# Peeling the first trips of the tile loops and shifting semaphore counts so that no wait is for zero

A Trainium2 kernel in raw Bass, reviewed for correctness before it was run.

## The reference

~~~python
import numpy as np
import jax
import jax.numpy as jnp
def _softmax(x, axis=-1):
    return jax.nn.softmax(x, axis=axis)
def _gelu(x):
    return jax.nn.gelu(x, approximate=True)
def _silu(x):
    return jax.nn.silu(x)
def _sigmoid(x):
    return jax.nn.sigmoid(x)
def _layernorm(x, axis=-1, eps=1e-05):
    m = jnp.mean(x, axis=axis, keepdims=True)
    v = jnp.var(x, axis=axis, keepdims=True)
    return (x - m) / jnp.sqrt(v + eps)
def _scatter_add(tgt, idx, src, axis=0):
    return tgt.at[idx].add(src)
def _segment_sum(src, seg, n):
    return jax.ops.segment_sum(src, seg, n)
kernel_name = 'mk_gps_d1_gnn_r8_d618f6'
def setup_inputs(seed: int=0):
    np.random.seed(seed)
    _w = jnp.asarray
    def _rec_inputs():
        import jax
        import jax.numpy as jnp
        _gk = jax.random.key(seed)
        x = -0.0003713 + 1 * jax.random.normal(jax.random.fold_in(_gk, 1), (6250, 256), jnp.float32)
        src = jax.random.randint(jax.random.fold_in(_gk, 2), (200000,), 0, 6250, jnp.int32)
        dst = jnp.minimum((6250 * jax.random.uniform(jax.random.fold_in(_gk, 3), (200000,)) ** 2.0).astype(jnp.int32), 49999)
        _o = jnp.argsort(dst, stable=True)
        src = src[_o]
        dst = dst[_o]
        edge_weight = jax.random.uniform(jax.random.fold_in(_gk, 12), (200000,), jnp.float32, 0.0, 0.999999)
        return (x, src, dst, edge_weight)
    x, src, dst, edge_weight = _rec_inputs()
    def _L0_gnn_setup():
        import jax, jax.numpy as jnp
        import numpy as np
        N_NODES = 6250
        N_EDGES = 100000
        D_IN = 256
        D_OUT = 256
        key = jax.random.key(seed)
        ks = jax.random.split(key, 7)
        stdv = 1.0 / np.sqrt(D_OUT)
        x = jax.random.normal(ks[0], (N_NODES, D_IN), dtype=jnp.float32)
        edge_src = jax.random.randint(ks[1], (N_EDGES,), 0, N_NODES, dtype=jnp.int32)
        edge_dst = jax.random.randint(ks[2], (N_EDGES,), 0, N_NODES, dtype=jnp.int32)
        edge_weight = jax.random.uniform(ks[3], (N_EDGES,), dtype=jnp.float32)
        W_self = jax.random.uniform(ks[4], (D_IN, D_OUT), minval=-stdv, maxval=stdv, dtype=jnp.float32)
        W_neighbor = jax.random.uniform(ks[5], (D_IN, D_OUT), minval=-stdv, maxval=stdv, dtype=jnp.float32)
        bias = jax.random.uniform(ks[6], (D_OUT,), minval=-stdv, maxval=stdv, dtype=jnp.float32)
        return {'x': x, 'edge_src': edge_src, 'edge_dst': edge_dst, 'edge_weight': edge_weight, 'W_self': W_self, 'W_neighbor': W_neighbor, 'bias': bias}
    _L0_gnn_all = _L0_gnn_setup()
    _L0_gnn_in = {k: v for k, v in _L0_gnn_all.items() if k in ('W_self', 'W_neighbor', 'bias')}
    del _L0_gnn_all
    def _L0_mix_setup():
        import jax, jax.numpy as jnp
        import numpy as np
        HEADS, DIM_HEAD = (8, 64)
        EPS = 1e-05
        def instance_norm(t):
            mu = jnp.mean(t, axis=-1, keepdims=True)
            var = jnp.mean((t - mu) ** 2, axis=-1, keepdims=True)
            return (t - mu) * jax.lax.rsqrt(var + EPS)
        key = jax.random.key(seed)
        k1, k2, k3, k4 = jax.random.split(key, 4)
        B, N, D = (8, 1024, 256)
        inner = HEADS * DIM_HEAD
        x = jax.random.normal(k1, (B, N, D), jnp.float32)
        w_qkv = jax.random.normal(k2, (3 * inner, D), jnp.float32) / np.sqrt(D).astype(np.float32)
        w_out = jax.random.normal(k3, (D, inner), jnp.float32) / np.sqrt(inner).astype(np.float32)
        b_out = 0.01 * jax.random.normal(k4, (D,), jnp.float32)
        return {'x': x, 'w_qkv': w_qkv, 'w_out': w_out, 'b_out': b_out}
    _L0_mix_all = _L0_mix_setup()
    _L0_mix_in = {k: v for k, v in _L0_mix_all.items() if k in ('w_qkv', 'w_out', 'b_out')}
    del _L0_mix_all
    def _L0_ffn_setup():
        import jax, jax.numpy as jnp
        import numpy as np
        B, S, D, H, E, K = (8, 1024, 256, 1024, 8, 2)
        key = jax.random.key(seed)
        ks = jax.random.split(key, 7)
        s_in = 1.0 / np.sqrt(D)
        s_hid = 1.0 / np.sqrt(H)
        return {'x': jax.random.normal(ks[0], (B, S, D), dtype=jnp.float32), 'Wg': jax.random.uniform(ks[1], (E, D), jnp.float32, -s_in, s_in), 'bg': jax.random.uniform(ks[2], (E,), jnp.float32, -s_in, s_in), 'W1': jax.random.uniform(ks[3], (E, H, D), jnp.float32, -s_in, s_in), 'b1': jax.random.uniform(ks[4], (E, H), jnp.float32, -s_in, s_in), 'W2': jax.random.uniform(ks[5], (E, D, H), jnp.float32, -s_hid, s_hid), 'b2': jax.random.uniform(ks[6], (E, D), jnp.float32, -s_hid, s_hid)}
    _L0_ffn_all = _L0_ffn_setup()
    _L0_ffn_in = {k: v for k, v in _L0_ffn_all.items() if k in ('Wg', 'bg', 'W1', 'b1', 'W2', 'b2')}
    del _L0_ffn_all
    return {'x': x, 'src': src, 'dst': dst, 'edge_weight': edge_weight, 'L0_gnn_W_self': _L0_gnn_in['W_self'], 'L0_gnn_W_neighbor': _L0_gnn_in['W_neighbor'], 'L0_gnn_bias': _L0_gnn_in['bias'], 'L0_mix_w_qkv': _L0_mix_in['w_qkv'], 'L0_mix_w_out': _L0_mix_in['w_out'], 'L0_mix_b_out': _L0_mix_in['b_out'], 'L0_ffn_Wg': _L0_ffn_in['Wg'], 'L0_ffn_bg': _L0_ffn_in['bg'], 'L0_ffn_W1': _L0_ffn_in['W1'], 'L0_ffn_b1': _L0_ffn_in['b1'], 'L0_ffn_W2': _L0_ffn_in['W2'], 'L0_ffn_b2': _L0_ffn_in['b2']}
def reference(x, src, dst, edge_weight, L0_gnn_W_self, L0_gnn_W_neighbor, L0_gnn_bias, L0_mix_w_qkv, L0_mix_w_out, L0_mix_b_out, L0_ffn_Wg, L0_ffn_bg, L0_ffn_W1, L0_ffn_b1, L0_ffn_W2, L0_ffn_b2):
    import jax
    import jax.numpy as jnp
    def _L0_gnn_ref(x, edge_src, edge_dst, edge_weight, W_self, W_neighbor, bias):
        import jax, jax.numpy as jnp
        import numpy as np
        N_NODES = 6250
        N_EDGES = 100000
        D_IN = 256
        D_OUT = 256
        act_self = x @ W_self
        support = x @ W_neighbor
        gathered = support[edge_src] * edge_weight[:, None]
        act_neighbor = jax.ops.segment_sum(gathered, edge_dst, num_segments=N_NODES)
        return act_self + act_neighbor + bias
    def _L0_mix_ref(x, w_qkv, w_out, b_out):
        import jax, jax.numpy as jnp
        import numpy as np
        HEADS, DIM_HEAD = (8, 64)
        EPS = 1e-05
        def instance_norm(t):
            mu = jnp.mean(t, axis=-1, keepdims=True)
            var = jnp.mean((t - mu) ** 2, axis=-1, keepdims=True)
            return (t - mu) * jax.lax.rsqrt(var + EPS)
        B, N, _ = x.shape
        H, Dh = (HEADS, DIM_HEAD)
        qkv = jnp.einsum('bnd,ed->bne', x, w_qkv)
        q, k, v = jnp.split(qkv, 3, axis=-1)
        def to_heads(t):
            return t.reshape(B, N, H, Dh).transpose(0, 2, 1, 3)
        q, k, v = (to_heads(q), to_heads(k), to_heads(v))
        k = instance_norm(k)
        v = instance_norm(v)
        dots = jnp.einsum('bhnd,bhne->bhde', k, v)
        out = jnp.einsum('bhnd,bhde->bhne', q, dots) / N
        out = out.transpose(0, 2, 1, 3).reshape(B, N, H * Dh)
        return jnp.einsum('bne,de->bnd', out, w_out) + b_out
    def _L0_ffn_ref(x, Wg, bg, W1, b1, W2, b2):
        import jax, jax.numpy as jnp
        import numpy as np
        B, S, D, H, E, K = (8, 1024, 256, 1024, 8, 2)
        gate_scores = jnp.einsum('bsd,ed->bse', x, Wg) + bg
        topk_scores, topk_idx = jax.lax.top_k(gate_scores, K)
        topk_probs = jax.nn.softmax(topk_scores, axis=-1)
        combine = jnp.sum(topk_probs[..., None] * jax.nn.one_hot(topk_idx, E, dtype=x.dtype), axis=-2)
        out = jnp.zeros_like(x)
        for e in range(E):
            h = jax.nn.relu(jnp.einsum('bsd,hd->bsh', x, W1[e]) + b1[e])
            y = jnp.einsum('bsh,dh->bsd', h, W2[e]) + b2[e]
            out = out + combine[..., e:e + 1] * y
        return out
    xn = _layernorm(x, axis=-1)
    x = x + _L0_gnn_ref(xn, src, dst, edge_weight, L0_gnn_W_self, L0_gnn_W_neighbor, L0_gnn_bias) + _L0_mix_ref(xn[None], L0_mix_w_qkv, L0_mix_w_out, L0_mix_b_out)[0]
    x = x + _L0_ffn_ref(_layernorm(x, axis=-1)[None], L0_ffn_Wg, L0_ffn_bg, L0_ffn_W1, L0_ffn_b1, L0_ffn_W2, L0_ffn_b2)[0]
    return x
_drawn_inputs = setup_inputs
def setup_inputs(seed=0):
    import zlib
    import numpy as np
    out = dict(_drawn_inputs(seed))
    spreads = {}
    factors = {'L0_gnn_bias': 3.005,
     'L0_mix_b_out': 8.0,
     'L0_ffn_bg': 3.778,
     'L0_ffn_b1': 8.0,
     'L0_ffn_b2': 8.0}
    for name, (base, spread) in spreads.items():
        noise = np.random.default_rng([zlib.crc32(name.encode()), seed]).standard_normal(out[name].shape)
        drawn = base * np.exp(spread * noise) if base else spread * noise
        out[name] = jnp.asarray(drawn.astype(out[name].dtype))
    for name, factor in factors.items():
        out[name] = (out[name] * factor).astype(out[name].dtype)
    return out
~~~

## The kernel before

This version passed the check below.

Parts that the change does not touch are left out, as marked.

~~~python
import numpy as np
import concourse.bass as bass
from concourse import mybir
from contextlib import ExitStack
F32 = mybir.dt.float32
I32 = mybir.dt.int32
ALU = mybir.AluOpType
ACT = mybir.ActivationFunctionType
AX = mybir.AxisListType
P = 128
NODES = 6250
TILES = -(-NODES // P)
ROWS = TILES * P
D = 256
KD = D // P
EDGES = 200000
GT = 8
RING = 4
GROUPS = RING * -(-EDGES // (P * GT * RING))
ECOLS = GROUPS * GT
HEADS, DH = 8, 64
INNER = HEADS * DH
PAIRS = INNER // P
E, H = 8, 1024
HJ = H // P
TOPK = 2
SLOT_TILES = 2 * -(-((ROWS * TOPK + E * (P - 1)) // P) // 2)
LEAST_TILES = ROWS * TOPK // P
EPS = 1e-5
assert TILES % 2 == 1
HALF = TILES // 2
def doublings(n):
    s = 1
    while s < n:
        yield s
        s *= 2
class Arena:
    def __init__(self, tensor):
        self.tensor, self.at = tensor, 0
    def take(self, *shape, dtype=F32):
        n = int(np.prod(shape))
        view = self.tensor[:, self.at:self.at + n]
        self.at += n
        if dtype != F32:
            view = view.bitcast(dtype)
        if len(shape) == 2:
            view = view.rearrange("p (a b) -> p a b", a=shape[0])
        elif len(shape) == 3:
            view = view.rearrange("p (a b c) -> p a b c", a=shape[0], b=shape[1])
        return view
class Tile:
    def __init__(self, t, s, uses):
        self.t, self.s, self.uses = t, s, uses
def over_tiles(eng, body):
    with eng.Fori(0, HALF) as i:
        body(Tile(i * 2, 0, i))
        body(Tile(i * 2 + 1, 1, i))
    body(Tile(TILES - 1, 0, HALF))
def over_tiles_lagged(eng, head, both, tail):
    head(Tile(0, 0, 0))
    with eng.Fori(0, HALF) as i:
        both(Tile(i * 2 + 1, 1, i), Tile(i * 2, 0, i))
        both(Tile(i * 2 + 2, 0, i + 1), Tile(i * 2 + 1, 1, i))
    tail(Tile(TILES - 1, 0, HALF))
class Steps:
    def __init__(self, eng, s):
        self.eng, self.s, self.n = eng, s, 0
    def __call__(self, ins):
        ins.then_inc(self.s, 1)
        self.n += 1
        self.eng.wait_ge(self.s, self.n)
def graph_layer(nc, x, src, dst, ew, w_self, w_nb, gnn_bias, w_q, w_kv, w_o, b_out, w_g, b_g, w_1, b_1, w_2, b_2, out):
    ctx = ExitStack()
    with ctx:
        def sb(name, shape, dt=F32):
            return ctx.enter_context(nc.sbuf_tensor(name, shape, dt))
        def ps(name, cols):
            return ctx.enter_context(nc.psum_tensor(name, [P, cols], F32))
        def sem(name):
            return ctx.enter_context(nc.semaphore(name))
        support_d = nc.dram_tensor("support_d", (ROWS, D), F32).ap()
        xnT_d = nc.dram_tensor("xnT_d", (TILES, P, D), F32).ap()
        x1_d = nc.dram_tensor("x1_d", (ROWS, D), F32).ap()
        xslot_d = nc.dram_tensor("xslot_d", (SLOT_TILES * P, D), F32).ap()
        yslot_d = nc.dram_tensor("yslot_d", (SLOT_TILES * P, D), F32).ap()
        rows = lambda t: t.rearrange("(t p) d -> p t d", p=P)
        ident = sb("ident", [P, P])
        iota = sb("iota", [P, P])
        ones = sb("ones", [P, P])
        before = sb("before", [P, P])
# ... lines 91 to 106 left out
        posx = sb("posx", [P, 2, TOPK], I32)
        ttab = sb("ttab", [1, 1 + SLOT_TILES], I32)
        wg = sb("wg", [P, KD, E])
        bg = sb("bg", [P, E])
# ... lines 111 to 120 left out
        G = early.take(RING, GT, D)
        S = early.take(GT, P)
# ... lines 123 to 127 left out
        mtot = early.take(KD, D)
        sq = early.take(2 * INNER)
        kvn = early.take(2 * INNER)
        dots = early.take(PAIRS, P)
        dwo = early.take(PAIRS, D)
        idxs = early.take(RING, GT, dtype=I32)
        wm = early.take(GT)
        kvs = early.take(3, 2 * HEADS)
        xk = early.take(KD, P)
        wmean = early.take(KD, 2 * HEADS)
        gmin = early.take(GROUPS)
        gmax = early.take(GROUPS)
        gcol = early.take(4)
        grow = early.take(6, GROUPS)
        zrow = early.take(7, D)
        assert early.at <= big.shape[1], early.at
        GH = GROUPS // 2
        psA = [ps(f"psA{i}", 512) for i in range(2)]
        psB = [ps(f"psB{i}", 512) for i in range(2)]
        psC = [ps(f"psC{i}", 512) for i in range(2)]
        psD = ps("psD", 512)
        psE = ps("psE", 512)
        passed = sem("passed")
        def wait_apart(eng, *waits):
            for w, v in waits:
                eng.wait_ge(w, v)
            eng.sem_inc(passed, 1)
        def within(v, low, high):
            return nc.s_assert_within(v, low, high, skip_runtime_bounds_check_because="it follows from the tables")
        def flat(v):
            return v.rearrange("p k n -> p (k n)")
        def per_head(v):
            return v.rearrange("p (h e) -> p h e", e=DH)
        def moments(step):
            me, ve, mo, vo = (st[:, :, i] for i in (1, 2, 4, 5))
            step(nc.vector.tensor_tensor(tmpa, me, mo, ALU.add))
            step(nc.vector.tensor_scalar(mean, tmpa, 0.5, None, ALU.mult))
            step(nc.vector.tensor_tensor(tmpb, me, mo, ALU.subtract))
            step(nc.vector.tensor_tensor(tmpa, tmpb, tmpb, ALU.mult))
            step(nc.vector.tensor_scalar(tmpb, tmpa, 0.25, None, ALU.mult))
            step(nc.vector.tensor_tensor(tmpa, ve, vo, ALU.add))
            step(nc.vector.scalar_tensor_tensor(out=var, in0=tmpa, scalar=1.0 / D, in1=tmpb, op0=ALU.mult, op1=ALU.add))
        x_in = [sem(f"x_in{c}") for c in range(7)]
        e_in, w_in, b_in = sem("e_in"), sem("w_in"), sem("b_in")
        k_done = sem("k_done")
        v1, v1b, v1c = sem("v1"), sem("v1b"), sem("v1c")
        stats1, std1 = sem("stats1"), sem("std1")
        rng_cols, rng_T, rng_red, rng_row = sem("rng_cols"), sem("rng_T"), sem("rng_red"), sem("rng_row")
        zeroed, xs_zero = sem("zeroed"), sem("xs_zero")
        xn_ready, xn_read, xT_ready = sem("xn_ready"), sem("xn_read"), sem("xT_ready")
        sup_mm, sup_ready = sem("sup_mm"), sem("sup_ready")
        xT_out = [sem(f"xT_out{s}") for s in range(2)]
        sup_out = [sem(f"sup_out{s}") for s in range(2)]
        with nc.Block() as block:
            @block.sync
            def _(sp):
# ... lines 184 to 188 left out
                xz = rows(xslot_d)
                zs = list(range(0, SLOT_TILES, 7))
                for z in zs:
                    n = min(7, SLOT_TILES - z)
                    sp.dma_start(xz[:, z:z + n, :], zrow[:, 0:n, :]).then_inc(xs_zero, 16)
                for z in range(LEAST_TILES, SLOT_TILES, 7):
                    n = min(7, SLOT_TILES - z)
                    sp.dma_start(rows(yslot_d)[:, z:z + n, :], zrow[:, 0:n, :]).then_inc(xs_zero, 16)
                    zs.append(z)
# ... lines 198 to 205 left out
                for o in (xT_out, sup_out):
                    sp.wait_ge(o[0], 16 * (HALF + 1))
                    sp.wait_ge(o[1], 16 * HALF)
            @block.gpsimd
            def _(pool):
# ... lines 211 to 226 left out
            @block.scalar
            def _(act):
                act.dma_start(bias[:, :], gnn_bias.partition_broadcast(P)).then_inc(b_in, 16)
                act.dma_start(bias2[:, :], b_out.partition_broadcast(P)).then_inc(b_in, 16)
                act.sem_inc(xT_ready, 2)
                act.wait_ge(k_done, 10)
                act.wait_ge(stats1, 1)
                nc.scalar.activation(std, var, ACT.Sqrt, bias=epsc[:, :], scale=1.0).then_inc(std1, 1)
                def evacuate(c):
                    wait_apart(act,
                               (xn_read, c.t + 3),
                               (xT_out[c.s], c.uses * 16),
                               (sup_mm, c.t + 1))
                    nc.scalar.activation(flat(xT[:, c.s, :, :]), psA[c.s][:, 0:D], ACT.Copy).then_inc(xT_ready, 1)
                over_tiles(act, evacuate)
            @block.vector
            def _(dve):
# ... lines 244 to 277 left out
                for c in range(7):
                    dve.wait_ge(x_in[c], 16)
                    with dve.Fori(7 * c, 7 * c + 7) as t:
                        nc.vector.bn_stats(st[:, t, :], acc[:, t, :]).then_inc(v1b, 1)
                dve.wait_ge(v1b, TILES)
# ... lines 283 to 292 left out
                def take_support(c):
                    wait_apart(dve,
                               (sup_mm, c.t + 3),
                               (sup_out[c.s], c.uses * 16))
                    nc.vector.tensor_copy(sup[:, c.s, :], psB[c.s][:, 0:D]).then_inc(sup_ready, 1)
                def both(c, b):
                    norm(c)
                    take_support(b)
                over_tiles_lagged(dve, norm, both, take_support)
            @block.tensor
            def _(pe):
# ... lines 304 to 312 left out
                for q in range(4):
                    last = nc.tensor.matmul(psB[1][0:1, q * GH:(q + 1) * GH], gcol[0:GH, q:q + 1],
                                            ident[0:GH, 0:GH], start=True, stop=True)
                last.then_inc(rng_row, 1)
                pe.wait_ge(w_in, 16)
# ... lines 318 to 324 left out
                def support(c):
                    pe.wait_ge(xT_ready, c.t + 3)
                    pe.wait_ge(sup_ready, c.t + 1)
                    for k in range(KD):
                        last = nc.tensor.matmul(psB[c.s][:, 0:D], xT[:, c.s, k, :], wn[:, k, :],
                                                start=(k == 0), stop=(k == KD - 1))
                    last.then_inc(sup_mm, 1)
                def both(c, b):
                    turn(c)
                    support(b)
                over_tiles_lagged(pe, turn, both, support)
        ed_in, kw_in, xk_in = sem("ed_in"), sem("kw_in"), sem("xk_in")
        idx_ready = sem("idx_ready")
        gathered = [sem(f"gathered{s}") for s in range(RING)]
        group_used = sem("group_used")
        v2, v2k, wm_ready, s_ready, s_used, ps_free = (sem(n) for n in (
            "v2", "v2k", "wm_ready", "s_ready", "s_used", "ps_free"))
        kv_w, kv_mm, kv_sq, kv_std, kvn_ready, dots_mm, dots_added = (sem(n) for n in (
            "kv_w", "kv_mm", "kv_sq", "kv_std", "kvn_ready", "dots_mm", "dots_added"))
        with nc.Block() as block:
            @block.sync
            def _(sp):
                sp.dma_start(srcs, src).then_inc(ed_in, 16)
                sp.dma_start(wts, ew).then_inc(ed_in, 16)
                sp.dma_start(wkv, w_kv.rearrange("(k p) d -> p k d", p=P)).then_inc(kw_in, 16)
                with sp.Fori(0, TILES) as i:
                    sp.wait_ge(kv_mm, i)
                    sp.dma_start(flat(xk), xnT_d[bass.ds(i, 1), :, :].rearrange("a p d -> (a p) d")).then_inc(xk_in, 16)
                sp.wait_ge(xk_in, 16 * TILES)
            @block.gpsimd
            def _(pool):
                pool.wait_ge(ed_in, 32)
                with pool.Fori(0, GROUPS // RING) as i:
                    for s in range(RING):
                        g = i * RING + s
                        wait_apart(pool, (group_used, g + 1))
                        nc.gpsimd.tensor_copy(idxs[:, s, :], srcs[:, bass.ds(g * GT, GT)]).then_inc(idx_ready, 1)
                        wait_apart(pool, (idx_ready, g + 1))
                        for t in range(GT):
                            nc.gpsimd.indirect_dma_start(
                                out=G[:, s, t, :], out_offset=None, in_=support_d,
                                in_offset=bass.IndirectOffsetOnAxis(ap=idxs[:, s, t:t + 1], axis=0),
                            ).then_inc(gathered[s], 16)
            @block.scalar
            def _(act):
                with act.Fori(0, TILES) as i:
                    wait_apart(act,
                               (kv_mm, i + 1),
                               (v2k, i * 2))
                    for c in range(2):
                        nc.scalar.activation(sq[:, c * INNER:(c + 1) * INNER], psA[c][:, :], ACT.Square).then_inc(kv_sq, 1)
                    act.wait_ge(v2k, i * 2 + 1)
                    nc.scalar.activation(kvs[:, 1, :], kvs[:, 0, :], ACT.Sqrt, bias=epsc[:, :],
                                         scale=1.0 / DH).then_inc(kv_std, 1)
            @block.vector
            def _(dve):
                step = Steps(dve, v2)
                dve.sem_inc(group_used, RING)
                dve.sem_inc(s_used, GT)
                dve.wait_ge(kw_in, 16)
                for k in range(KD):
                    w = per_head(wkv[:, k, :])
                    step(nc.vector.tensor_reduce(wmean[:, k, :], w, AX.X, ALU.add))
                    step(nc.vector.tensor_scalar(wmean[:, k, :], wmean[:, k, :], 1.0 / DH, None, ALU.mult))
                    step(nc.vector.tensor_tensor(w, w, wmean[:, k, :].unsqueeze(2).to_broadcast([P, 2 * HEADS, DH]),
                                                 ALU.subtract))
                step(nc.vector.memset(dots, 0.0))
                dve.sem_inc(kv_w, 1)
                dve.wait_ge(ed_in, 32)
                def group(i, s):
                    g = i * RING + s
                    first = dve.value_load(gtab[0:1, 0, bass.ds(g, 1)], min_val=0, max_val=GROUPS * TILES)
                    end = dve.value_load(gtab[0:1, 1, bass.ds(g, 1)], min_val=1, max_val=GROUPS * TILES)
                    block0 = dve.value_load(gtab[0:1, 2, bass.ds(g, 1)], min_val=0, max_val=TILES - 1)
                    cols = bass.ds(g * GT, GT)
                    with dve.Fori(first, end) as n:
                        b = within(dve.snap(n - first + block0), 0, TILES - 1)
                        nc.vector.scalar_tensor_tensor(
                            out=wm, in0=dblk[:, cols], scalar=blockno[:, bass.ds(b, 1)],
                            in1=wts[:, cols], op0=ALU.is_equal, op1=ALU.mult).then_inc(wm_ready, 1)
                        dve.wait_ge(wm_ready, n + 1)
                        for t in range(GT):
                            dve.wait_ge(s_used, n * GT + t + 1)
                            nc.vector.tensor_scalar(
                                S[:, t, :], iota[:, :], dloc[:, bass.ds(g * GT + t, 1)], wm[:, t:t + 1],
                                ALU.is_equal, ALU.mult).then_inc(s_ready, 1)
                        dve.wait_ge(s_used, n * GT + 2 * GT)
                        dve.wait_ge(ps_free, n)
                        nc.vector.tensor_tensor(acc[:, b, :], acc[:, b, :], psB[0][:, 0:D], ALU.add).then_inc(ps_free, 1)
                    dve.sem_inc(group_used, 1)
                with dve.Fori(0, GROUPS // RING) as i:
                    dve.wait_ge(kv_sq, i * 2 + 2)
                    nc.vector.tensor_reduce(kvs[:, 0, :], per_head(sq), AX.X, ALU.add).then_inc(v2k, 1)
                    dve.wait_ge(kv_std, i + 1)
                    nc.vector.reciprocal(kvs[:, 2, :], kvs[:, 1, :]).then_inc(v2k, 1)
                    dve.wait_ge(v2k, i * 2 + 2)
                    dve.wait_ge(dots_mm, i)
                    for c in range(2):
                        nc.vector.tensor_tensor(
                            per_head(kvn[:, c * INNER:(c + 1) * INNER]), per_head(psA[c][:, :]),
                            kvs[:, 2, c * HEADS:(c + 1) * HEADS].unsqueeze(2).to_broadcast([P, HEADS, DH]),
                            ALU.mult).then_inc(kvn_ready, 1)
                    group(i, 0)
                    dve.wait_ge(dots_mm, i + 1)
                    dve.wait_ge(dots_added, i)
                    nc.vector.tensor_tensor(flat(dots), flat(dots), psC[0][:, :], ALU.add).then_inc(dots_added, 1)
                    for s in range(1, RING):
                        group(i, s)
            @block.tensor
            def _(pe):
                pe.wait_ge(kv_w, 1)
                def group(i, s):
                    g = i * RING + s
                    first = pe.value_load(gtab[0:1, 0, bass.ds(g, 1)], min_val=0, max_val=GROUPS * TILES)
                    end = pe.value_load(gtab[0:1, 1, bass.ds(g, 1)], min_val=1, max_val=GROUPS * TILES)
                    wait_apart(pe, (gathered[s], i * (16 * GT) + 16 * GT))
                    with pe.Fori(first, end) as n:
                        pe.wait_ge(ps_free, n)
                        for t in range(GT):
                            pe.wait_ge(s_ready, n * GT + t + 1)
                            nc.tensor.matmul(psB[0][:, 0:D], S[:, t, :], G[:, s, t, :],
                                             start=(t == 0), stop=(t == GT - 1)).then_inc(s_used, 1)
                with pe.Fori(0, GROUPS // RING) as i:
                    pe.wait_ge(xk_in, i * 16 + 16)
                    pe.wait_ge(kvn_ready, i * 2)
                    for c in range(2):
                        for k in range(KD):
                            last = nc.tensor.matmul(psA[c][:, :], xk[:, k, :], wkv[:, k, c * INNER:(c + 1) * INNER],
                                                    start=(k == 0), stop=(k == KD - 1))
                    last.then_inc(kv_mm, 1)
                    group(i, 0)
                    pe.wait_ge(kvn_ready, i * 2 + 2)
                    pe.wait_ge(dots_added, i)
                    for h in range(PAIRS):
                        cols = slice(h * P, (h + 1) * P)
                        last = nc.tensor.matmul(psC[0][:, cols], kvn[:, INNER + h * P:INNER + (h + 1) * P],
                                                kvn[:, cols], start=True, stop=True)
                    last.then_inc(dots_mm, 1)
                    for s in range(1, RING):
                        group(i, s)
        m_in, masked, dwo_mm, dwo_ready, m_mm, m_ready = (sem(n) for n in (
            "m_in", "masked", "dwo_mm", "dwo_ready", "m_mm", "m_ready"))
        v3, v3b, v3c = sem("v3"), sem("v3b"), sem("v3c")
        xl_in = [sem(f"xl_in{s}") for s in range(2)]
        x1_mm, x1_add = sem("x1_mm"), sem("x1_add")
        stats3, std3, x1_out = sem("stats3"), sem("std3"), sem("x1_out")
        xn3_ready, xn3_read, xT3_ready, gate_mm = (sem(n) for n in ("xn3_ready", "xn3_read", "xT3_ready", "gate_mm"))
        gap, gap_exp, chosen, counted = (sem(n) for n in ("gap", "gap_exp", "chosen", "counted"))
        route = Arena(big)
        route.at = 5 * ECOLS
        TE = (TILES, E)
        lg, eq, cand, one1, one2, lg2, both_, ta, tb, exc, slot = (route.take(*TE) for _ in range(11))
        m1, m2, i1, gapv, gexp, den = (route.take(TILES) for _ in range(6))
        te, tc, td, base = (route.take(E) for _ in range(4))
        te_i = route.take(E, dtype=I32)
        trow = route.take(2, SLOT_TILES)
        nt_i = route.take(4, dtype=I32)
        posf = route.take(TILES)
        assert route.at <= 5 * ECOLS + RING * GT * D
        with nc.Block() as block:
            @block.sync
            def _(sp):
# ... lines 487 to 501 left out
            @block.scalar
            def _(act):
                act.sem_inc(xT3_ready, 2)
                act.wait_ge(stats3, 1)
                nc.scalar.activation(std, var, ACT.Sqrt, bias=epsc[:, :], scale=1.0).then_inc(std3, 1)
                def evacuate(c):
                    wait_apart(act,
                               (xn3_read, c.t + 3),
                               (gate_mm, c.t + 1))
                    nc.scalar.activation(flat(xT[:, c.s, :, :]), psA[c.s][:, 0:D], ACT.Copy).then_inc(xT3_ready, 1)
                over_tiles(act, evacuate)
                act.wait_ge(gap, 1)
                nc.scalar.activation(gexp, gapv, ACT.Exp).then_inc(gap_exp, 1)
            @block.vector
            def _(dve):
# ... lines 517 to 533 left out
                def stats(c):
                    wait_apart(dve, (x1_add, c.t + 3))
                    nc.vector.bn_stats(st[:, c.t, :], acc[:, c.t, :]).then_inc(v3b, 1)
                def both(c, b):
                    add(c)
                    stats(b)
                dve.sem_inc(x1_add, 2)
                over_tiles_lagged(dve, add, both, stats)
                dve.wait_ge(v3b, TILES)
                moments(step)
# ... lines 544 to 603 left out
                step(nc.vector.tensor_scalar(nt_i[:, 1:2], nt_i[:, 0:1], 1, None, ALU.arith_shift_right))
                step(nc.vector.tensor_copy(ttab[0:1, 0:1], nt_i[0:1, 1:2]))
                step(nc.vector.tensor_scalar(trow[0:1, 0, :], iota[0:1, 0:SLOT_TILES], a[0:1, 0:1], None, ALU.is_ge))
                for e in range(1, E - 1):
                    step(nc.vector.scalar_tensor_tensor(
                        out=trow[0:1, e % 2, :], in0=iota[0:1, 0:SLOT_TILES], scalar=a[0:1, e:e + 1],
                        in1=trow[0:1, 1 - e % 2, :], op0=ALU.is_ge, op1=ALU.add))
                step(nc.vector.tensor_copy(ttab[0:1, 1:], trow[0:1, E % 2, :]))
            @block.tensor
            def _(pe):
# ... lines 614 to 618 left out
                for h in range(PAIRS):
                    last = nc.tensor.matmul(psA[h // 2][:, (h % 2) * D:(h % 2 + 1) * D], dots[:, h, :], wo[:, h, :],
                                            start=True, stop=True)
                last.then_inc(dwo_mm, 1)
                pe.wait_ge(dwo_ready, 1)
# ... lines 624 to 629 left out
                def product(c):
                    pe.wait_ge(xl_in[c.s], c.uses * 16 + 16)
                    pe.wait_ge(x1_add, c.t + 1)
                    for k in range(KD):
# ... lines 634 to 644 left out
                def gate(c):
# ... lines 646 to 649 left out
                    last.then_inc(gate_mm, 1)
                def both(c, b):
                    turn(c)
                    gate(b)
                over_tiles_lagged(pe, turn, both, gate)
                pe.wait_ge(chosen, 1)
                nc.tensor.matmul(psC[0][:, 0:TILES * E], before[:, :], flat(both_), start=True, stop=True)
                nc.tensor.matmul(psC[1][:, 0:TILES * E], ones[:, :], flat(both_), start=True, stop=True).then_inc(counted, 1)
        late = Arena(big)
        w1 = late.take(E * KD, H)
        w2 = late.take(E * HJ, D)
        ew_in = sem("ew_in")
        row_ready, row_free = sem("row_ready"), [sem(f"row_free{s}") for s in range(2)]
        with nc.Block() as block:
            @block.sync
            def _(sp):
# ... lines 666 to 672 left out
            def _(dve):
                def norm(c):
                    wait_apart(dve, (row_free[c.s], c.uses * (16 * TOPK)))
                    for k in range(TOPK):
                        nc.vector.tensor_copy(posx[:, c.s, k:k + 1], pos[:, k, bass.ds(c.t, 1)]).then_inc(row_ready, 1)
# ... lines 678 to 681 left out
            def _(pool):
                def scatter(c):
                    wait_apart(pool, (row_ready, c.t * 3 + 3))
                    for k in range(TOPK):
                        nc.gpsimd.indirect_dma_start(
                            out=xslot_d, out_offset=bass.IndirectOffsetOnAxis(ap=posx[:, c.s, k:k + 1], axis=0),
                            in_=xn[:, c.s, :], in_offset=None).then_inc(row_free[c.s], 16)
                over_tiles(pool, scatter)
                pool.wait_ge(row_free[0], 16 * TOPK * (HALF + 1))
                pool.wait_ge(row_free[1], 16 * TOPK * HALF)
        work = Arena(accs)
        hid = work.take(2, H)
        hT = work.take(2, HJ, P)
        b2 = work.take(E, D)
        xs = work.take(2, D)
        xsT = work.take(2, KD, P)
        y = work.take(2, D)
        b2_in = sem("b2_in")
        xs_in = [sem(f"xs_in{s}") for s in range(2)]
        y_out = [sem(f"y_out{s}") for s in range(2)]
        xs_read, xsT_ready, g1_done, hid_ready, hid_read, hT_ready, g2_done, y_ready = (sem(n) for n in (
            "xs_read", "xsT_ready", "g1_done", "hid_ready", "hid_read", "hT_ready", "g2_done", "y_ready"))
        class Slots(Tile):
            pass
        def over_slots(eng, head, both, tail):
            m = eng.value_load(ttab[0:1, 0:1], min_val=1, max_val=SLOT_TILES // 2 - 1)
            head(Tile(0, 0, 0))
            with eng.Fori(0, m) as i:
                both(Tile(i * 2 + 1, 1, i), Tile(i * 2, 0, i), True)
                both(Tile(i * 2 + 2, 0, i + 1), Tile(i * 2 + 1, 1, i), True)
            both(Tile(m * 2 + 1, 1, m), Tile(m * 2, 0, m), False)
            tail(Tile(m * 2 + 1, 1, m))
        with nc.Block() as block:
            @block.sync
            def _(sp):
                sp.dma_start(b2, b_2.partition_broadcast(P)).then_inc(b2_in, 16)
                xr = xslot_d.rearrange("(t p) d -> t p d", p=P)
                yr = yslot_d.rearrange("(t p) d -> t p d", p=P)
                def load(t, s):
                    sp.dma_start(xs[:, s, :], xr[bass.ds(t, 1), :, :].rearrange("a p d -> (a p) d")).then_inc(xs_in[s], 16)
                def store(b):
                    sp.wait_ge(y_ready, b.t + 3)
                    sp.dma_start(yr[bass.ds(b.t, 1), :, :].rearrange("a p d -> (a p) d"), y[:, b.s, :]).then_inc(y_out[b.s], 16)
                def head(c):
                    load(0, 0)
                    load(1, 1)
                def both(c, b, more):
                    if more:
                        sp.wait_ge(xs_read, c.t)
                        load(c.t + 1, b.s)
                    store(b)
                def tail(c):
                    store(c)
                    wait_apart(sp,
                               (y_out[0], c.uses * 16 + 16),
                               (y_out[1], c.uses * 16 + 16))
                over_slots(sp, head, both, tail)
            @block.scalar
            def _(act):
                act.sem_inc(xsT_ready, 2)
                act.sem_inc(hT_ready, 2 * HJ)
                def take_xs(t, s):
                    wait_apart(act,
                               (xs_read, t + 1),
                               (g1_done, t + 1))
                    nc.scalar.activation(flat(xsT[:, s, :, :]), psA[0][:, 0:D], ACT.Copy).then_inc(xsT_ready, 1)
                def relu(b):
                    e = act.value_load(ttab[0:1, bass.ds(b.t + 1, 1)], min_val=0, max_val=E - 1)
                    wait_apart(act,
                               (hid_read, b.t + 3),
                               (g2_done, b.t + 1))
                    for j in range(HJ):
                        nc.scalar.activation(hT[:, b.s, j, :], psB[j // 4][:, (j % 4) * P:(j % 4 + 1) * P], ACT.Relu,
                                             bias=b1T[:, bass.ds(e * HJ + j, 1)]).then_inc(hT_ready, 1)
                def head(c):
                    take_xs(0, 0)
                    take_xs(1, 1)
                def both(c, b, more):
                    relu(b)
                    if more:
                        take_xs(c.t + 1, b.s)
                over_slots(act, head, both, relu)
            @block.vector
            def _(dve):
                dve.sem_inc(hid_ready, 2 * 2)
                dve.sem_inc(y_ready, 2)
                dve.wait_ge(b2_in, 16)
                def take_hidden(c):
                    wait_apart(dve,
                               (g1_done, c.t + 3),
                               (hid_read, c.t + 1))
                    for i in range(2):
                        nc.vector.tensor_copy(hid[:, c.s, i * 512:(i + 1) * 512], psC[i][:, :]).then_inc(hid_ready, 1)
                def take_y(b):
                    e = dve.value_load(ttab[0:1, bass.ds(b.t + 1, 1)], min_val=0, max_val=E - 1)
                    dve.wait_ge(g2_done, b.t + 3)
                    dve.wait_ge(y_out[b.s], b.uses * 16)
                    nc.vector.tensor_tensor(y[:, b.s, :], (psD, psE)[b.s][:, 0:D], b2[:, e, :], ALU.add).then_inc(y_ready, 1)
                def both(c, b, more):
                    take_hidden(c)
                    take_y(b)
                over_slots(dve, take_hidden, both, take_y)
            @block.tensor
            def _(pe):
                pe.sem_inc(g1_done, 2)
                pe.sem_inc(g2_done, 2)
                pe.sem_inc(hid_read, 2)
                def turn_x(t, s, uses):
                    pe.wait_ge(xs_in[s], uses * 16 + 16)
                    pe.wait_ge(xsT_ready, t + 2)
                    for k in range(KD):
                        last = nc.tensor.transpose(psA[0][:, k * P:(k + 1) * P], xs[:, s, k * P:(k + 1) * P], ident[:, :])
                    last.then_inc(xs_read, 1)
                def first(c):
                    e = pe.value_load(ttab[0:1, bass.ds(c.t + 1, 1)], min_val=0, max_val=E - 1)
                    pe.wait_ge(xsT_ready, c.t + 3)
                    pe.wait_ge(hid_ready, c.t * 2 + 4)
                    for i in range(2):
                        for k in range(KD):
                            last = nc.tensor.matmul(psC[i][:, :], xsT[:, c.s, k, :],
                                                    w1[:, e * KD + k, i * 512:(i + 1) * 512],
                                                    start=(k == 0), stop=(k == KD - 1))
# ... lines 804 to 811 left out
                def second(b):
                    e = pe.value_load(ttab[0:1, bass.ds(b.t + 1, 1)], min_val=0, max_val=E - 1)
                    pe.wait_ge(hT_ready, b.t * HJ + 3 * HJ)
                    pe.wait_ge(y_ready, b.t + 1)
# ... lines 816 to 819 left out
                def head(c):
                    turn_x(0, 0, 0)
                    turn_x(1, 1, 0)
                    first(c)
                def both(c, b, more):
                    turn_hidden(b)
                    first(c)
                    if more:
                        turn_x(c.t + 1, b.s, b.uses + 1)
                    second(b)
                def tail(c):
                    turn_hidden(c)
                    second(c)
                over_slots(pe, head, both, tail)
        last_ = Arena(accs)
        x1r = last_.take(2, D)
# ... lines 836 to 838 left out
        y_in = [sem(f"y_in{s}") for s in range(2)]
        o_out = [sem(f"o_out{s}") for s in range(2)]
        pos_ready, o_half, o_ready = sem("pos_ready"), sem("o_half"), sem("o_ready")
        with nc.Block() as block:
            @block.sync
            def _(sp):
                def head(c):
                    sp.dma_start(x1r[:, c.s, :], x1_d[bass.ds(c.t * P, P), :]).then_inc(x1_in[c.s], 16)
                def store(b):
                    sp.wait_ge(o_ready, b.t + 3)
                    sp.dma_start(out[bass.ds(b.t * P, P), :], osum[:, b.s, :]).then_inc(o_out[b.s], 16)
                def both(c, b):
                    sp.wait_ge(o_ready, c.t + 1)
                    head(c)
                    store(b)
                over_tiles_lagged(sp, head, both, store)
                sp.wait_ge(o_out[0], 16 * (HALF + 1))
                sp.wait_ge(o_out[1], 16 * HALF)
            @block.gpsimd
            def _(pool):
                def gather(c):
                    wait_apart(pool, (o_ready, c.t + 1))
                    for k in range(TOPK):
                        nc.gpsimd.tensor_copy(posx[:, c.s, k:k + 1], pos[:, k, bass.ds(c.t, 1)]).then_inc(pos_ready, 1)
                    wait_apart(pool, (pos_ready, c.t * 2 + 2))
                    for k in range(TOPK):
                        nc.gpsimd.indirect_dma_start(
                            out=yk[:, c.s * TOPK + k, :], out_offset=None, in_=yslot_d,
                            in_offset=bass.IndirectOffsetOnAxis(ap=posx[:, c.s, k:k + 1], axis=0),
                        ).then_inc(y_in[c.s], 16)
                over_tiles(pool, gather)
            @block.vector
            def _(dve):
                dve.sem_inc(o_ready, 2)
                def combine(c):
                    dve.wait_ge(x1_in[c.s], c.uses * 16 + 16)
                    dve.wait_ge(y_in[c.s], c.uses * 32 + 32)
                    dve.wait_ge(o_out[c.s], c.uses * 16)
                    nc.vector.scalar_tensor_tensor(
                        out=osum[:, c.s, :], in0=yk[:, c.s * TOPK, :], scalar=p1[:, bass.ds(c.t, 1)],
                        in1=x1r[:, c.s, :], op0=ALU.mult, op1=ALU.add).then_inc(o_half, 1)
                    dve.wait_ge(o_half, c.t + 1)
                    nc.vector.scalar_tensor_tensor(
                        out=osum[:, c.s, :], in0=yk[:, c.s * TOPK + 1, :], scalar=p2[:, bass.ds(c.t, 1)],
                        in1=osum[:, c.s, :], op0=ALU.mult, op1=ALU.add).then_inc(o_ready, 1)
                over_tiles(dve, combine)
def kernel(**a):
    import concourse.bacc as bacc
    from concourse.bass_utils import run_bass_kernel_spmd
    def np_(name):
        return np.ascontiguousarray(np.asarray(a[name]))
    def padded(v, n, value=0):
        return np.concatenate([v, np.full((n - len(v), *v.shape[1:]), value, v.dtype)])
    def edge_cols(v):
        return np.ascontiguousarray(v.reshape(ECOLS, P).T)
    wqkv = np_("L0_mix_w_qkv")
    arrays = {
        "x": padded(np_("x"), ROWS),
        "src": edge_cols(padded(np_("src"), ECOLS * P)),
        "dst": edge_cols(padded(np_("dst"), ECOLS * P, NODES - 1)),
        "ew": edge_cols(padded(np_("edge_weight"), ECOLS * P)),
        "w_self": np_("L0_gnn_W_self"),
        "w_nb": np_("L0_gnn_W_neighbor"),
# ... lines 902 to 914 left out
    args = [nc.dram_tensor(n, v.shape, mybir.dt.from_np(v.dtype), kind="ExternalInput").ap() for n, v in arrays.items()]
    out = nc.dram_tensor("out", (ROWS, D), F32, kind="ExternalOutput").ap()
# ... lines 917 to 920 left out
~~~

## The change

The change removes waits that are trivially true. `over_tiles`, `over_tiles_lagged` and `over_slots` run their first pair of tiles as straight code with constant counts, and a new `wait` helper drops any constant wait of zero. In the edge and key-value block, where the loops stay rolled, the semaphores are credited with one increment up front and the waits are raised to match. `wait_apart` now adds its `passed` increment only when a count is a register value.

~~~diff
--- before.py
+++ after.py
@@ -51,18 +51,25 @@
 class Tile:
     def __init__(self, t, s, uses):
         self.t, self.s, self.uses = t, s, uses
 def over_tiles(eng, body):
-    with eng.Fori(0, HALF) as i:
+    body(Tile(0, 0, 0))
+    body(Tile(1, 1, 0))
+    with eng.Fori(1, HALF) as i:
         body(Tile(i * 2, 0, i))
         body(Tile(i * 2 + 1, 1, i))
     body(Tile(TILES - 1, 0, HALF))
 def over_tiles_lagged(eng, head, both, tail):
     head(Tile(0, 0, 0))
-    with eng.Fori(0, HALF) as i:
+    both(Tile(1, 1, 0), Tile(0, 0, 0))
+    both(Tile(2, 0, 1), Tile(1, 1, 0))
+    with eng.Fori(1, HALF) as i:
         both(Tile(i * 2 + 1, 1, i), Tile(i * 2, 0, i))
         both(Tile(i * 2 + 2, 0, i + 1), Tile(i * 2 + 1, 1, i))
     tail(Tile(TILES - 1, 0, HALF))
+def wait(eng, semaphore, value):
+    if not isinstance(value, int) or value > 0:
+        eng.wait_ge(semaphore, value)
 class Steps:
     def __init__(self, eng, s):
         self.eng, self.s, self.n = eng, s, 0
     def __call__(self, ins):
@@ -149,10 +156,11 @@
         psE = ps("psE", 512)
         passed = sem("passed")
         def wait_apart(eng, *waits):
             for w, v in waits:
-                eng.wait_ge(w, v)
-            eng.sem_inc(passed, 1)
+                wait(eng, w, v)
+            if any(not isinstance(v, int) for _, v in waits):
+                eng.sem_inc(passed, 1)
         def within(v, low, high):
             return nc.s_assert_within(v, low, high, skip_runtime_bounds_check_because="it follows from the tables")
         def flat(v):
             return v.rearrange("p k n -> p (k n)")
@@ -347,9 +355,9 @@
                 sp.dma_start(srcs, src).then_inc(ed_in, 16)
                 sp.dma_start(wts, ew).then_inc(ed_in, 16)
                 sp.dma_start(wkv, w_kv.rearrange("(k p) d -> p k d", p=P)).then_inc(kw_in, 16)
                 with sp.Fori(0, TILES) as i:
-                    sp.wait_ge(kv_mm, i)
+                    sp.wait_ge(kv_mm, i + 2)
                     sp.dma_start(flat(xk), xnT_d[bass.ds(i, 1), :, :].rearrange("a p d -> (a p) d")).then_inc(xk_in, 16)
                 sp.wait_ge(xk_in, 16 * TILES)
             @block.gpsimd
             def _(pool):
@@ -369,19 +377,21 @@
             def _(act):
                 with act.Fori(0, TILES) as i:
                     wait_apart(act,
                                (kv_mm, i + 1),
-                               (v2k, i * 2))
+                               (v2k, i * 2 + 1))
                     for c in range(2):
                         nc.scalar.activation(sq[:, c * INNER:(c + 1) * INNER], psA[c][:, :], ACT.Square).then_inc(kv_sq, 1)
-                    act.wait_ge(v2k, i * 2 + 1)
+                    act.wait_ge(v2k, i * 2 + 2)
                     nc.scalar.activation(kvs[:, 1, :], kvs[:, 0, :], ACT.Sqrt, bias=epsc[:, :],
                                          scale=1.0 / DH).then_inc(kv_std, 1)
             @block.vector
             def _(dve):
                 step = Steps(dve, v2)
                 dve.sem_inc(group_used, RING)
                 dve.sem_inc(s_used, GT)
+                for free in (ps_free, v2k, dots_added, kvn_ready):
+                    dve.sem_inc(free, 1)
                 dve.wait_ge(kw_in, 16)
                 for k in range(KD):
                     w = per_head(wkv[:, k, :])
                     step(nc.vector.tensor_reduce(wmean[:, k, :], w, AX.X, ALU.add))
@@ -408,54 +418,56 @@
                             nc.vector.tensor_scalar(
                                 S[:, t, :], iota[:, :], dloc[:, bass.ds(g * GT + t, 1)], wm[:, t:t + 1],
                                 ALU.is_equal, ALU.mult).then_inc(s_ready, 1)
                         dve.wait_ge(s_used, n * GT + 2 * GT)
-                        dve.wait_ge(ps_free, n)
+                        dve.wait_ge(ps_free, n + 1)
                         nc.vector.tensor_tensor(acc[:, b, :], acc[:, b, :], psB[0][:, 0:D], ALU.add).then_inc(ps_free, 1)
                     dve.sem_inc(group_used, 1)
                 with dve.Fori(0, GROUPS // RING) as i:
                     dve.wait_ge(kv_sq, i * 2 + 2)
                     nc.vector.tensor_reduce(kvs[:, 0, :], per_head(sq), AX.X, ALU.add).then_inc(v2k, 1)
                     dve.wait_ge(kv_std, i + 1)
                     nc.vector.reciprocal(kvs[:, 2, :], kvs[:, 1, :]).then_inc(v2k, 1)
-                    dve.wait_ge(v2k, i * 2 + 2)
-                    dve.wait_ge(dots_mm, i)
+                    dve.wait_ge(v2k, i * 2 + 3)
+                    dve.wait_ge(dots_mm, i + 1)
                     for c in range(2):
                         nc.vector.tensor_tensor(
                             per_head(kvn[:, c * INNER:(c + 1) * INNER]), per_head(psA[c][:, :]),
                             kvs[:, 2, c * HEADS:(c + 1) * HEADS].unsqueeze(2).to_broadcast([P, HEADS, DH]),
                             ALU.mult).then_inc(kvn_ready, 1)
                     group(i, 0)
-                    dve.wait_ge(dots_mm, i + 1)
-                    dve.wait_ge(dots_added, i)
+                    dve.wait_ge(dots_mm, i + 2)
+                    dve.wait_ge(dots_added, i + 1)
                     nc.vector.tensor_tensor(flat(dots), flat(dots), psC[0][:, :], ALU.add).then_inc(dots_added, 1)
                     for s in range(1, RING):
                         group(i, s)
             @block.tensor
             def _(pe):
+                pe.sem_inc(kv_mm, 1)
+                pe.sem_inc(dots_mm, 1)
                 pe.wait_ge(kv_w, 1)
                 def group(i, s):
                     g = i * RING + s
                     first = pe.value_load(gtab[0:1, 0, bass.ds(g, 1)], min_val=0, max_val=GROUPS * TILES)
                     end = pe.value_load(gtab[0:1, 1, bass.ds(g, 1)], min_val=1, max_val=GROUPS * TILES)
                     wait_apart(pe, (gathered[s], i * (16 * GT) + 16 * GT))
                     with pe.Fori(first, end) as n:
-                        pe.wait_ge(ps_free, n)
+                        pe.wait_ge(ps_free, n + 1)
                         for t in range(GT):
                             pe.wait_ge(s_ready, n * GT + t + 1)
                             nc.tensor.matmul(psB[0][:, 0:D], S[:, t, :], G[:, s, t, :],
                                              start=(t == 0), stop=(t == GT - 1)).then_inc(s_used, 1)
                 with pe.Fori(0, GROUPS // RING) as i:
                     pe.wait_ge(xk_in, i * 16 + 16)
-                    pe.wait_ge(kvn_ready, i * 2)
+                    pe.wait_ge(kvn_ready, i * 2 + 1)
                     for c in range(2):
                         for k in range(KD):
                             last = nc.tensor.matmul(psA[c][:, :], xk[:, k, :], wkv[:, k, c * INNER:(c + 1) * INNER],
                                                     start=(k == 0), stop=(k == KD - 1))
                     last.then_inc(kv_mm, 1)
                     group(i, 0)
-                    pe.wait_ge(kvn_ready, i * 2 + 2)
-                    pe.wait_ge(dots_added, i)
+                    pe.wait_ge(kvn_ready, i * 2 + 3)
+                    pe.wait_ge(dots_added, i + 1)
                     for h in range(PAIRS):
                         cols = slice(h * P, (h + 1) * P)
                         last = nc.tensor.matmul(psC[0][:, cols], kvn[:, INNER + h * P:INNER + (h + 1) * P],
                                                 kvn[:, cols], start=True, stop=True)
@@ -703,11 +715,13 @@
             "xs_read", "xsT_ready", "g1_done", "hid_ready", "hid_read", "hT_ready", "g2_done", "y_ready"))
         class Slots(Tile):
             pass
         def over_slots(eng, head, both, tail):
-            m = eng.value_load(ttab[0:1, 0:1], min_val=1, max_val=SLOT_TILES // 2 - 1)
+            m = eng.value_load(ttab[0:1, 0:1], min_val=LEAST_TILES // 2 - 1, max_val=SLOT_TILES // 2 - 1)
             head(Tile(0, 0, 0))
-            with eng.Fori(0, m) as i:
+            both(Tile(1, 1, 0), Tile(0, 0, 0), True)
+            both(Tile(2, 0, 1), Tile(1, 1, 0), True)
+            with eng.Fori(1, m) as i:
                 both(Tile(i * 2 + 1, 1, i), Tile(i * 2, 0, i), True)
                 both(Tile(i * 2 + 2, 0, i + 1), Tile(i * 2 + 1, 1, i), True)
             both(Tile(m * 2 + 1, 1, m), Tile(m * 2, 0, m), False)
             tail(Tile(m * 2 + 1, 1, m))
@@ -774,9 +788,9 @@
                         nc.vector.tensor_copy(hid[:, c.s, i * 512:(i + 1) * 512], psC[i][:, :]).then_inc(hid_ready, 1)
                 def take_y(b):
                     e = dve.value_load(ttab[0:1, bass.ds(b.t + 1, 1)], min_val=0, max_val=E - 1)
                     dve.wait_ge(g2_done, b.t + 3)
-                    dve.wait_ge(y_out[b.s], b.uses * 16)
+                    wait(dve, y_out[b.s], b.uses * 16)
                     nc.vector.tensor_tensor(y[:, b.s, :], (psD, psE)[b.s][:, 0:D], b2[:, e, :], ALU.add).then_inc(y_ready, 1)
                 def both(c, b, more):
                     take_hidden(c)
                     take_y(b)
@@ -872,9 +886,9 @@
                 dve.sem_inc(o_ready, 2)
                 def combine(c):
                     dve.wait_ge(x1_in[c.s], c.uses * 16 + 16)
                     dve.wait_ge(y_in[c.s], c.uses * 32 + 32)
-                    dve.wait_ge(o_out[c.s], c.uses * 16)
+                    wait(dve, o_out[c.s], c.uses * 16)
                     nc.vector.scalar_tensor_tensor(
                         out=osum[:, c.s, :], in0=yk[:, c.s * TOPK, :], scalar=p1[:, bass.ds(c.t, 1)],
                         in1=x1r[:, c.s, :], op0=ALU.mult, op1=ALU.add).then_inc(o_half, 1)
                     dve.wait_ge(o_half, c.t + 1)
~~~

## The check

The check is the build for the chip, then a run in the instruction-level simulator with its race detector on. The run must end, and the outputs must be finite and agree with the reference within bounds. The ways it can end:

A. it passes
B. a data race: two accesses to the same memory (SBUF, PSUM or DRAM) that nothing orders, a PSUM bank conflict among them
C. a semaphore race: a wait that different increments can meet, or an increment or clear that is not ordered with a wait and can change what the wait sees
D. deadlock or hang: instructions wait on each other for ever, whether the build finds the cycle, the simulator stops, or the run times out
E. NaN or inf turns up in an output or on the way
F. wrong values: finite, but they differ from the reference by more than the check allows
G. a read of memory that was never written or still holds another tile's data, or an access out of bounds
H. the build refuses the kernel: no space, an operand or instruction that the hardware rules do not allow, or a check of the builder such as low-precision accumulation
I. the chip stops the program with an error

## The review, before the run

**Riskiest: the credited semaphores of the edge block.** Each credit of one must raise every wait on that semaphore by exactly one.

- `ps_free`: credited by `dve.sem_inc(free, 1)`. The PE and DVE waits both go from `n` to `n + 1`. Consistent.
- `v2k`: credited. ACT goes from `i * 2` to `i * 2 + 1` and from `i * 2 + 1` to `i * 2 + 2`. DVE goes from `i * 2 + 2` to `i * 2 + 3`. Consistent.
- `dots_added`: PE and DVE both go from `i` to `i + 1`. Consistent.
- `kvn_ready`: PE goes from `i * 2` to `i * 2 + 1` and from `i * 2 + 2` to `i * 2 + 3`. Consistent.
- `dots_mm`: credited by PE. DVE goes from `i` to `i + 1` and from `i + 1` to `i + 2`. Consistent.
- `kv_mm`: credited by `pe.sem_inc(kv_mm, 1)`. SP goes from `i` to `i + 2`, a rise of two. ACT keeps `(kv_mm, i + 1)`, a rise of zero. Both are wrong. They should be `i + 1` for SP and `i + 2` for ACT.

**Trip 0 of `kv_mm`.** SP runs `sp.wait_ge(kv_mm, i + 2)`, which needs 2, before it loads `xk`. The credit gives 1. The only other increment is `last.then_inc(kv_mm, 1)`, after PE's matmuls. PE stands before those at `pe.wait_ge(xk_in, i * 16 + 16)`, which needs 16. `xk_in` comes only from the DMA that SP is holding back. SP waits for PE and PE waits for SP, with `kv_mm` at 1 and `xk_in` at 0.

**The other engines.** ACT passes `kv_mm >= 1` on the credit and squares `psA` before any product of this block is there. DVE reduces that, gets `kv_std`, reaches `v2k` 3 and writes `kvn`. It then enters `group(0, 0)`.

There `s_used` starts at `GT` = 8. The eight one-hot writes pass, and `dve.wait_ge(s_used, n * GT + 2 * GT)` needs 16, which only PE can supply. ACT's second trip needs `kv_mm` 2. Pool fills its four ring slots and then needs `group_used` 5. Every engine stops.

**What could be reported earlier.** ACT's early read covers `psA[c][:, :]`, all 512 columns. The evacuation visible in the first block uses only `0:D` of `psA`, so columns 256 to 511 may still hold the NaN fill. If a NaN inside the run stops the simulator, that would be reported before the stall. The early read is also unsynchronised against PE's write of `psA`, but that write never executes, and block 1's accesses are separated by the block end.

**Peeled loops, checked.**

- `TILES` = 49 and `HALF` = 24. Peeled tiles 0 and 1, `Fori(1, 24)` for 2 to 47 and the tail at 48 cover each tile once.
- The lagged form keeps the same order of `head`, `both` and `tail`, with `uses` 0 and 1 in the peeled calls.
- The dropped waits (`xT_out`, `sup_out`, `row_free`, `y_out`, `o_out` at `uses` 0) were for zero, so no ordering is lost.
- `passed` is never waited on in the code shown. Leaving out its increment for constants removes no dependency, and consecutive constant waits already occur elsewhere.
- `over_slots`: `LEAST_TILES` = 98, so the new minimum of `m` is 48, and `SLOT_TILES` = 106 gives a maximum of 52. `Fori(1, m)` is never empty, and the two peeled calls replace trip 0 exactly.

**Unchanged and safe.** `GROUPS // RING` = 49 equals `TILES`, so the trips of SP, ACT, PE and DVE match. Shapes, dtypes, bank use and arithmetic are untouched. No operand changes its layout, so a build refusal is unlikely.

**Least trusted place:** `sp.wait_ge(kv_mm, i + 2)` together with ACT's unchanged `(kv_mm, i + 1)`. The cycle between SP and PE closes at trip 0 whatever the data.

Chances: A 1%, B 4%, C 4%, D 76%, E 6%, F 1%, G 6%, H 1%, I 1%.

Forecast: D.

## The result

The version read memory that it had not written, or went out of bounds.

~~~text
RuntimeError: Attempt to read data for psum tensor psA0 (id: 1) accessed memory that's partially uninitialized
~~~

## The repair

A later version passed the same check. Against the failing version:

~~~diff
--- before.py
+++ after.py
@@ -350,19 +350,19 @@
         kv_w, kv_mm, kv_sq, kv_std, kvn_ready, dots_mm, dots_added = (sem(n) for n in (
             "kv_w", "kv_mm", "kv_sq", "kv_std", "kvn_ready", "dots_mm", "dots_added"))
         with nc.Block() as block:
             @block.sync
             def _(sp):
                 sp.dma_start(srcs, src).then_inc(ed_in, 16)
                 sp.dma_start(wts, ew).then_inc(ed_in, 16)
                 sp.dma_start(wkv, w_kv.rearrange("(k p) d -> p k d", p=P)).then_inc(kw_in, 16)
                 with sp.Fori(0, TILES) as i:
-                    sp.wait_ge(kv_mm, i + 2)
+                    sp.wait_ge(kv_mm, i + 1)
                     sp.dma_start(flat(xk), xnT_d[bass.ds(i, 1), :, :].rearrange("a p d -> (a p) d")).then_inc(xk_in, 16)
                 sp.wait_ge(xk_in, 16 * TILES)
             @block.gpsimd
             def _(pool):
                 pool.wait_ge(ed_in, 32)
                 with pool.Fori(0, GROUPS // RING) as i:
                     for s in range(RING):
                         g = i * RING + s
                         wait_apart(pool, (group_used, g + 1))
@@ -371,19 +371,19 @@
                         for t in range(GT):
                             nc.gpsimd.indirect_dma_start(
                                 out=G[:, s, t, :], out_offset=None, in_=support_d,
                                 in_offset=bass.IndirectOffsetOnAxis(ap=idxs[:, s, t:t + 1], axis=0),
                             ).then_inc(gathered[s], 16)
             @block.scalar
             def _(act):
                 with act.Fori(0, TILES) as i:
                     wait_apart(act,
-                               (kv_mm, i + 1),
+                               (kv_mm, i + 2),
                                (v2k, i * 2 + 1))
                     for c in range(2):
                         nc.scalar.activation(sq[:, c * INNER:(c + 1) * INNER], psA[c][:, :], ACT.Square).then_inc(kv_sq, 1)
                     act.wait_ge(v2k, i * 2 + 2)
                     nc.scalar.activation(kvs[:, 1, :], kvs[:, 0, :], ACT.Sqrt, bias=epsc[:, :],
                                          scale=1.0 / DH).then_inc(kv_std, 1)
             @block.vector
             def _(dve):
                 step = Steps(dve, v2)
~~~

## Which parts matter

Each of these was run through the same check:

- only the part of the repair at lines 359 to 359 (from `sp.wait_ge(kv_mm, i + 2)`) of the failing version: read memory that it had not written, or went out of bounds, as before
- only the part of the repair at lines 380 to 380 (from `(kv_mm, i + 1),`) of the failing version: deadlocked ("DeadlockException: Deadlock detected! / simulate(): machine quiescent with 6 timeline(s) still parked — deadlock: /   core 0 I-4732: parked on SemWait { wait: SyncWait { sync_type: semaphore, id: 148, ant_name: Some("kv_mm"), wait_mode: sem_ge_reg, wait_value: None, wait_reg: Some("SP_tmp_629") }, receive_overhead_ns: 0 }")

## Why

The fault is two waits on `kv_mm` that no longer match its new starting value. The change adds `pe.sem_inc(kv_mm, 1)`, so every wait on that semaphore has to rise by one. SP's wait rose by two, from `i` to `i + 2`. ACT's wait `(kv_mm, i + 1)` did not rise at all.

**The reported failure.** On trip 0 ACT needs `kv_mm` at 1 and `v2k` at 1.

- PE gives the first as a credit, before `pe.wait_ge(kv_w, 1)`.
- DVE gives the second as a credit, before `dve.wait_ge(kw_in, 16)`.

Neither credit stands for finished work. ACT therefore goes straight to `ACT.Square` on `psA[c][:, :]`, starting with `psA[0]`.

PE's products for this block stand behind `kv_w` and `xk_in`, so none is in `psA` yet. The read covers all 512 columns. The evacuation in the first block reads only `psA[c.s][:, 0:D]`, which is 256 columns. That fits the message that `psA0` is "partially uninitialized".

In the version before, `kv_mm` started at 0. The same `i + 1` then meant that the product of trip `i` was finished.

**The second fault, hidden behind the first.** In SP's loop `sp.wait_ge(kv_mm, i + 2)` stands before the DMA that raises `xk_in`. In PE's loop `pe.wait_ge(xk_in, i * 16 + 16)` stands before the matmuls and `last.then_inc(kv_mm, 1)`.

At trip 0 SP needs 2 and only the credit of 1 is there. SP waits for PE's first product, and PE waits for SP's first load. The uninitialised read ended the run before this cycle could be reported.

**What each line of the repair does.** The runs of the parts separate the two.

- With only SP's wait set to `i + 1`, the read of unwritten memory remains. SP may now load `xk`, but ACT still passes on the credits alone.
- With only ACT's wait set to `i + 2`, that message is gone and the run deadlocks. The timeline quoted is parked on `kv_mm`, with a wait register named `SP_tmp_629`.
- With both, the check passes.

ACT's line removes the reported failure. SP's line is also needed for the program to end.

Both lines are cures. With the credit, `i + 2` on ACT again means that `i + 1` products are finished. `i + 1` on SP again means that `i` products are finished before `xk` is overwritten. These are the meanings of the version before.

The repair leaves the rest of the change as it was, and the repaired version passes. The peeled loops, the `wait` helper, the new condition in `wait_apart`, and the credits on `ps_free`, `v2k`, `dots_added`, `kvn_ready` and `dots_mm` are therefore not the cause.

**Not settled.** The message names neither the engine nor the columns. ACT follows from the run with only its line repaired, together with the code, where DVE's read of `psA` stands behind ACT's squares. Columns 256 to 511 are an inference, since the first block's transposes are left out of the printed code. The deadlock text lists one of six parked timelines. That the cycle closes at trip 0 comes from counting, not from the tool.

## On a chip

Yes: by the code, SP and PE wait for each other whatever the data, so the kernel would hang, and ACT would first square whatever PSUM held, because the Trainium skill's PSUM page says that data there persists from earlier kernels. No chip run is shown.

## The review in hindsight

The review named the cause and the exact repair: "They should be `i + 1` for SP and `i + 2` for ACT." It then chose D, with 76% there and 6% on G.

The step that went wrong is the ranking of the two consequences. It saw that "columns 256 to 511 may still hold the NaN fill", but made the outcome hang on "If a NaN inside the run stops the simulator". That treated the early read as a question of NaN spreading. The simulator also follows which PSUM bytes have been written, and the read itself was refused.

It also followed ACT, DVE and Pool past that read to the point where "Every engine stops". The code gives the order before any run: ACT has nothing in front of `psA[c][:, :]` at trip 0 but two credits, while the simulator reported the later deadlock with the "machine quiescent", after the engines had run as far as they could. A faulty read that comes first is reported first.

The SP and PE cycle it described is real. The run with only ACT's line repaired ended in a deadlock, and the timeline quoted from it is parked on `kv_mm`.

## What to carry to other kernels

When a semaphore is given a credit at the start, list every wait on it on every engine and check that each rises by exactly that credit. A wait that rises too little can let its reader pass before its data exists, and one that rises too much can close a cycle. When one edit leaves both, place them in time: here the simulator refused the read of unwritten memory before the engines had all parked, and repairing it alone uncovered the deadlock.
